# A change to a kernel

A Trainium2 kernel in raw Bass. Each change is traced through the code before it is run; then its result is given, and at the end why.

## The inputs

From the reference program:

~~~python
kernel_name = 'mk_conv_attn_hybrid_d2_conv_nhwc768_r4_7c8586'
~~~

The reference program's inputs, by name, type and shape:

~~~text
x: float32 [16, 16, 16, 192]
L0_conv_W1: float32 [192, 192]
L0_conv_b1: float32 [192]
L1_attn_ln_w: float32 [192]
L1_attn_ln_b: float32 [192]
L1_attn_W_hidden: float32 [768, 192]
L1_attn_b_hidden: float32 [768]
L1_attn_W_qk: float32 [32, 192]
L1_attn_b_qk: float32 [32]
L1_attn_gamma: float32 [2, 32]
L1_attn_beta: float32 [2, 32]
L1_attn_W_out: float32 [192, 384]
L1_attn_b_out: float32 [192]
L1_ffn_Wr: float32 [8, 192]
L1_ffn_Wi: float32 [8, 768, 192]
L1_ffn_bi: float32 [8, 768]
L1_ffn_Wo: float32 [8, 192, 768]
L1_ffn_bo: float32 [8, 192]
~~~

## The kernel

This version passes the check below. Parts that the changes do not touch are left out, as marked.

~~~python
from contextlib import ExitStack
import numpy as np
import concourse.bass as bass
from concourse import mybir
IMAGES, SIDE, D = 16, 16, 192
TOKENS = IMAGES * SIDE * SIDE
SEQ = SIDE * SIDE
P = 128
HALVES = SEQ // P
GROUPS = 32
GC = D // GROUPS
BLOCK = 3
BROWS = -(-SIDE // BLOCK)
FCH = 2 * BROWS * BLOCK * BLOCK
NFC = BROWS // 2
KC = 96
NKC = D // KC
HID = 2 * D
QK = 32
EXPERTS, FF = 8, 768
FCHUNKS = FF // P
KA = P
KB = D - P
BIAS_HI, BIAS_LO = KB, 96
KBB = BIAS_LO + 1
VR = HID + EXPERTS
SLICE = VR + HID
OUT_W = D + EXPERTS
assert 2 * KB == P and BIAS_LO > BIAS_HI
REGION = TOKENS + P
SPARE = EXPERTS * REGION
ID, WEIGHT, DATA = 0, 1, 2
ROW = DATA + D
WIDE = D + KB
ROWS_P = TOKENS // P
TWO = 2 * P
HALF_TILES = (2 * TOKENS + EXPERTS * (P - 1)) // P
PAIRS = (HALF_TILES - EXPERTS) // 2
SINGLES = HALF_TILES - 2 * PAIRS
MOE_TILES = PAIRS + SINGLES
assert TWO == SEQ and PAIRS % 2 == 1 and SINGLES >= EXPERTS
MAX_PAIRS = TOKENS // TWO
FIRST_TILES = 3
assert FIRST_TILES % 2 == 1 and FIRST_TILES < PAIRS
assert 2 * (TOKENS - 2 * SEQ) - EXPERTS * (TWO - 1) > FIRST_TILES * TWO
LN_EPS = 1e-5
SCALED = IMAGES - 4
X_GROUPS = (1, 1, 2, 4, 8)
assert sum(X_GROUPS) == IMAGES
_WIDTHS = [("ident", P), ("ones", P), ("before", P), ("fwd0", 2 * FCH), ("fwd1", 2 * FCH),
# ... lines 51 to 54 left out
CONST_AT, CONST_W = {}, 0
# ... lines 56 to 60 left out
    def put(name, a):
        lo, _ = CONST_AT[name]
        c[:a.shape[0], lo:lo + a.shape[1]] = a
# ... lines 64 to 102 left out
def wait(eng, sem, value):
    if isinstance(value, int) and value <= 0:
        return
    eng.wait_ge(sem, value)
def wait_alone(eng, sem, value, held):
    eng.wait_ge(held, 16)
    eng.wait_ge(sem, value)
class Chain:
    def __init__(self, eng, sem):
        self.eng, self.sem, self.count, self.extra = eng, sem, 0, 0
    def mark(self, ins):
        ins.then_inc(self.sem, 1)
        self.count += 1
    def wait(self):
        self.eng.wait_ge(self.sem, self.count + self.extra)
    def link(self, ins):
        self.mark(ins)
        self.wait()
def pipeline(eng, step, first, last, ahead, behind, unroll=1, parity=False, chain=None, per=0, upto=None, skip=0):
    assert not parity or unroll == 2
    def run(i, odd):
        step(i, odd) if parity else step(i)
    n = last + 1 - behind
    lo, hi = behind + 1 + skip, (n if upto is None else upto) - ahead
    hi -= (hi - lo) % unroll
    for i in range(first, lo):
        run(i, i % 2)
    with eng.Fori(lo, hi - unroll + 1, unroll) as i:
        if chain:
            start = chain.count
            chain.extra = (i - lo) * per
        for u in range(unroll):
            run(i + u if u else i, (lo + u) % 2)
    if chain:
        assert chain.count - start == per * unroll, (chain.count - start, per)
        chain.count = start + per * (hi - lo)
        chain.extra = 0
    for i in range(hi, last + 1):
        run(i, i % 2)
def build(nc, x, consts, w1, b1, ln_w, ln_b, w_hid, w_qk, b_hid, b_qk, b_i, gamma, beta, w_out, w_out_t, b_out, b_col, w_r,
          w_i, w_o, b_o, out):
    f32, f32r, i32, bf16 = mybir.dt.float32, mybir.dt.float32r, mybir.dt.int32, mybir.dt.bfloat16
    ALU, ACT, AX = mybir.AluOpType, mybir.ActivationFunctionType, mybir.AxisListType
    ds = bass.ds
    lists = nc.dram_tensor("lists", (SPARE + TWO, ROW), f32, kind="Internal").ap()
    ctx = ExitStack()
    with ctx:
        def sb(name, shape, dt=f32):
            return ctx.enter_context(nc.sbuf_tensor(name, shape, dt))
        def sem(name):
            return ctx.enter_context(nc.semaphore(name))
        const = sb("const", [P, CONST_W])
        def K(name, rows=P):
            lo, hi = CONST_AT[name]
            return const[0:rows, lo:hi]
        w_o_sb = sb("w_o_sb", [P, EXPERTS, FCHUNKS, D])
        X = sb("X", [P, IMAGES * HALVES, D])
# ... lines 160 to 202 left out
        hT = sb("hT", [P, 2, FCHUNKS, TWO])
# ... lines 204 to 252 left out
        tile_expert = sb("tile_expert", [1, MOE_TILES], i32)
# ... lines 254 to 260 left out
        LATE = 3
        late = we_all[:, EXPERTS - LATE:EXPERTS, :].rearrange("p e f -> p (e f)")
        late_at = [0]
        def late_buffer(width, rows=P):
            at = late_at[0]
            late_at[0] += width
            assert late_at[0] <= LATE * 2 * FF
            return late[0:rows, at:at + width]
# ... lines 269 to 275 left out
        b_i_sb = sb("b_i_sb", [P, EXPERTS * FCHUNKS])
        b_o_sb = sb("b_o_sb", [P, EXPERTS, D])
        slot_rows = conv_only[:, 0:4 * slot_width].rearrange("p (b t c) -> p b t c", b=2, t=2)
        meta = sb("meta", [P, MOE_TILES, 2, 2], i32)
        sA_hi, sA_lo, sB = nA_hi, nA_lo, nB
        y_at = CONST_AT["fwd0"][0]
        assert y_at + 4 * D <= CONST_AT["inv1c"][1]
        y_sb = const[:, y_at:y_at + 4 * D].rearrange("p (b t c) -> p b t c", b=2, t=2)
        y_row = sb("y_row", [P, 2, 2], i32)
        y_id = sb("y_id", [P, 2, 2], i32)
        no_offset = sb("no_offset", [P, 2], i32)
        ps = ctx.enter_context(nc.psum_tensor("ps", [P, 8, 512], f32))
        ps_coef = ps[0:KC, 0:2, 0:NFC * FCH]
        ps_mix = ps[:, 2:4, :].rearrange("p b (k c) -> p (b k) c", c=256)[0:FCH, 0:NFC, 0:D]
        ps_conv = ps[:, 4, 0:HALVES * D].rearrange("p (t c) -> p t c", c=D)
        ps_gsum, ps_gsq = ps[:, 5, 0:GROUPS], ps[:, 6, 0:GROUPS]
        ps_nT = ps[:, 0, :].rearrange("p (k n) -> p k n", k=2)
        ps_z = ps[0:QK, 1, 0:SEQ]
        ps_sim = ps[:, 1, :].rearrange("p (t n) -> p t n", t=HALVES)
        ps_v = ps[:, 2:4, 0:HID]
# ... lines 296 to 299 left out
        ps_rows_before = ps[:, 7, 384:384 + EXPERTS]
        ps_rows_all = ps[:, 7, 448:448 + EXPERTS]
        ps_table = [ps[0:1, 5, 0:2 * P], ps[0:1, 7, 0:2 * P], ps[0:1, 7, 2 * P:4 * P]]
        prep_at = np.cumsum([0, HID, QK, 2 * EXPERTS, HID // P * EXPERTS]).tolist()
        ps_b_hid, ps_b_qk = ps[0:KBB, 7, 0:HID], ps[0:KBB, 7, prep_at[1]:prep_at[2]]
        ps_sums = ps[:, 7, prep_at[2]:prep_at[3]].rearrange("p (n e) -> p n e", n=2)
        ps_out_r = ps[:, 7, prep_at[3]:prep_at[4]].rearrange("p (c e) -> p c e", e=EXPERTS)
        ps_h = ps[:, 0:FCHUNKS // 2, :].rearrange("p b (c n) -> p b c n", c=2)
        ps_sT = ps[:, 3, :].rearrange("p (k n) -> p k n", k=2)
        ps_y = ps[:, 7, 0:2 * D].rearrange("p (t c) -> p t c", c=D)
        ld_const, ld_rest, ld_w1, ld_attn, ld_exp = (sem(f"ld_{n}") for n in ("const", "rest", "w1", "attn", "exp"))
        ld_x = [sem(f"ld_x{n}") for n in range(len(X_GROUPS))]
        ld_hid, ld_prep, wide_done, prep_ps, prep_done = (
            sem(n) for n in ("ld_hid", "ld_prep", "wide_done", "prep_ps", "prep_done"))
        ld_wi, id_done = sem("ld_wi"), [sem(f"id_done_{n}") for n in ("even", "odd")]
        we_hi_done, we_done = sem("we_hi_done"), sem("we_done")
        hi_done, parts_done = sem("hi_done"), sem("parts_done")
        nT_hi_done, nB_bias_done = sem("nT_hi_done"), sem("nB_bias_done")
        bf_set = sem("bf_set")
        ones_set = sem("ones_set")
        dve_self, pool_self = sem("dve_self"), sem("pool_self")
        gsum_in, gsum_done = sem("gsum_in"), sem("gsum_done")
        xc_done, sq_done = sem("xc_done"), sem("sq_done")
        gsq_in, gsq_done, grs_done, xn_done = sem("gsq_in"), sem("gsq_done"), sem("grs_done"), sem("xn_done")
# ... lines 324 to 347 left out
        rows_in = [sem(f"rows_in_{n}") for n in ("even", "odd")]
        twin_done = sem("twin_done")
        sT_ps, sT_done, meta_done, h_ps, h_done, y_ps, y_read, added = (
            sem(n) for n in ("sT_ps", "sT_done", "meta_done", "h_ps", "h_done",
                             "y_ps", "y_read", "added"))
        y_done = [sem(f"y_done_{n}") for n in ("even", "odd")]
        block = ctx.enter_context(nc.Block())
        CONV = dict(first=-4, last=IMAGES, ahead=4, behind=1, unroll=2, parity=True)
        ATTN = dict(first=-1, last=IMAGES, ahead=2, behind=1, unroll=2)
        MOE = dict(first=-1, last=MOE_TILES, ahead=1, behind=1, unroll=2, parity=True, upto=PAIRS)
        def rows_of(j):
            return 1 if isinstance(j, int) and j >= PAIRS else 2
        def added_before(j):
            if isinstance(j, int):
                return 32 * min(j, PAIRS) + 16 * max(j - PAIRS, 0)
            return j * 32
        def absent(i, n=IMAGES):
            return isinstance(i, int) and not 0 <= i < n
        def under_conv(i):
            return isinstance(i, int) and i == 0
        def tiles(i):
            return ds(i * HALVES, HALVES)
        def grouped(ap):
            return ap.rearrange("p t (g c) -> p t g c", c=GC)
        def over_channels(ap):
            return ap.unsqueeze(1).unsqueeze(3).broadcast_to((P, HALVES, GROUPS, GC))
        def pad_lists(eng, experts, done):
            eng.wait_ge(ends_done, 1)
            for e in experts:
                at = eng.value_load(list_end[0:1, e:e + 1], min_val=e * REGION, max_val=e * REGION + TOKENS)
                eng.dma_start(lists[ds(at, P), :], pad_rows[:, :]).then_inc(done, 16)
        @block.sync
        def _(sp):
            split = CONST_AT["ones"][1]
            sp.dma_start(const[:, 0:split], consts[:, 0:split]).then_inc(ld_const, 16)
            first = 0
            for n, (group, images) in enumerate(zip(ld_x, X_GROUPS)):
                here = slice(first * HALVES, (first + images) * HALVES)
                sp.dma_start(X[:, here, :], x[:, here, :]).then_inc(group, 16)
                first += images
                if n == 1:
# ... lines 389 to 403 left out
            sp.dma_start(b_out_sb[:, :], b_out.partition_broadcast(P)).then_inc(ld_attn, 16)
            sp.dma_start(b_o_sb[:, :, :], b_o.partition_broadcast(P)).then_inc(ld_attn, 16)
            for e in range(EXPERTS - LATE):
                sp.dma_start(we_all[:, e, :], w_i[:, e, :]).then_inc(ld_wi, 16)
            for e in range(EXPERTS):
                sp.dma_start(w_o_sb[:, e, :, :], w_o[:, e, :, :]).then_inc(ld_exp, 16)
            sp.wait_ge(pads_ready, 1)
            sp.dma_start(out[TOKENS:TOKENS + P, :], pad_rows[:, DATA:ROW]).then_inc(stored, 16)
# ... lines 412 to 414 left out
            def store(i):
                wait_alone(sp, t2_done, i + 1, ld_const)
                sp.dma_start(ov[:, tiles(i), :], X[:, tiles(i), :]).then_inc(stored, 16)
            sp.wait_ge(prep_done, 2)
            for e in range(EXPERTS - LATE, EXPERTS):
                sp.dma_start(we_all[:, e, :], w_i[:, e, :]).then_inc(ld_wi, 16)
            with sp.Fori(0, IMAGES) as i:
                store(i)
            def load_tile(j, odd):
                at = sp.value_load(tile_row[0:1, ds(j, 1)], min_val=0, max_val=SPARE)
                n = rows_of(j)
                sp.dma_start(slot_rows[:, odd, 0:n, 0:ROW],
                             lists[ds(at, n * P), :].rearrange("(p t) c -> p t c", t=n)).then_inc(rows_in[odd], 16)
            sp.wait_ge(tiles_done, 2)
            sp.wait_ge(scattered, 16 * 2 * HALVES * (IMAGES - 2))
# ... lines 430 to 432 left out
            def load_next(j, odd):
                wait_alone(sp, sT_ps, j - 1, ld_const)
                sp.wait_ge(meta_done, j - 1)
                load_tile(j, odd)
# ... lines 437 to 449 left out
        def _(pool):
# ... lines 451 to 458 left out
            chain.link(pool.memset(ln_b_wide, 0.0))
            pool.wait_ge(ld_const, 16)
            def widen():
                pool.wait_ge(ld_hid, 16 * 4)
                pool.wait_ge(ld_prep, 16 * 6)
                for row in (BIAS_HI, BIAS_LO):
                    pool.tensor_copy(ln_b_wide[:, :, row:row + 1], ln_sb[:, 1, :].unsqueeze(2))
                for k in range(NKC):
                    last = pool.tensor_scalar(b_wide[:, k, :], K("ones", KC), b_col_sb[:, k:k + 1], None, ALU.mult)
                last.then_inc(wide_done, 1)
            def set_up_lists():
                chain.link(pool.memset(pad_rows[:, :], 0.0))
                chain.link(pool.memset(no_offset[:, :], 0))
                chain.link(pool.memset(minus_half[:, :], -0.5))
                chain.link(pool.memset(next_ids[:, :], HALVES))
                pool.wait_ge(ld_rest, 16)
                chain.link(pool.tensor_copy(pad_rows[:, ID:ID + 1].bitcast(i32), K("pad_id")))
                pool.tensor_copy(list_at[:, :], K("list_base")).then_inc(pads_ready, 1)
                for rows in (row_a, row_b):
                    chain.link(pool.tensor_copy(rows[:, :, ID:ID + 1].bitcast(i32), K("ids").unsqueeze(2)))
                chain.link(pool.tensor_copy(before_bf[:, :], K("before")))
                pool.tensor_copy(ones_bf[:, :], K("ones")).then_inc(bf_set, 1)
                pool.wait_ge(bf_set, 1)
            def conv_step(i, odd):
                if isinstance(i, int) and i == IMAGES - 2:
                    set_up_lists()
                if not absent(i + 3):
                    wait(pool, xn_done, i + 2)
                    wait(pool, sq_done, i + 2)
                    wait_alone(pool, gmean_done, i + 4, ld_const)
                    pool.tensor_tensor(grouped(xc[:, 1 - odd, :, :]), grouped(X[:, tiles(i + 3), :]),
                                       over_channels(gmean[:, :]), ALU.subtract).then_inc(xc_done, 1)
                if isinstance(i, int) and i == 0:
                    widen()
                if not absent(i + 2):
                    wait_alone(pool, grs_done, i + 3, ld_const)
                    wait(pool, coef_ps, i + 2)
                    pool.tensor_tensor(grouped(xn[:, :, :]), grouped(xc[:, odd, :, :]),
                                       over_channels(grs[:, :]), ALU.mult).then_inc(xn_done, 1)
            pipeline(pool, conv_step, **CONV)
            def attn_step(i):
                r = i - 1
                if not absent(r):
                    wait_alone(pool, u_var_done, r + 1, ld_const)
                    wait(pool, u_done, r)
                    pool.tensor_tensor(u_pow[:, :], u_var[:, :], minus_half[:, :], ALU.pow).then_inc(u_pow_done, 1)
                if not absent(i):
                    whole = X[:, tiles(i), :]
                    wait_alone(pool, sum_done, i + 1, ld_const)
                    pool.tensor_tensor(whole, whole, b_out_sb[:, :].unsqueeze(1).broadcast_to((P, HALVES, D)),
                                       ALU.add).then_inc(base_done, 1)
                if not absent(r):
                    wait(pool, scattered, r * (16 * 2 * HALVES))
                    for rows, ids_done in ((row_a, ids_a_done), (row_b, ids_b_done)):
                        ids = rows[:, :, ID:ID + 1].bitcast(i32)
                        pool.tensor_tensor(ids, ids, next_ids[:, :].unsqueeze(2), ALU.add).then_inc(ids_done, 1)
                    wait_alone(pool, row_a_done, r + 1, ld_const)
                    pool.tensor_copy(row_b[:, :, DATA:ROW], row_a[:, :, DATA:ROW]).then_inc(row_b_done, 1)
                    wait_alone(pool, ids_a_done, r + 1, ld_const)
                    pool.wait_ge(ids_b_done, r + 1)
                    pool.wait_ge(row_b_done, r + 1)
                    pool.wait_ge(weights_done, r + 1)
                    pool.wait_ge(slots_done, r + 1)
                    for c, rows in enumerate((row_a, row_b)):
                        for t in range(HALVES):
                            pool.indirect_dma_start(
                                out=lists, out_offset=bass.IndirectOffsetOnAxis(ap=slots[:, c, t:t + 1], axis=0),
                                in_=rows[:, t, :], in_offset=None).then_inc(scattered, 16)
            pool.wait_ge(ld_attn, 16 * 5)
            pipeline(pool, attn_step, **ATTN)
            pad_lists(pool, range(EXPERTS // 2, EXPERTS), padded_late)
            pool.wait_ge(stored, 16 * (IMAGES + 1))
            def add_rows(j, odd, nth):
                n = rows_of(j)
                pool.wait_ge(y_done[odd], nth)
                wait(pool, added, added_before(j))
                pool.tensor_tensor(y_id[:, odd, 0:n], y_row[:, odd, 0:n], no_offset[:, 0:n],
                                   ALU.add).then_inc(id_done[odd], 1)
                wait_alone(pool, id_done[odd], nth, ld_const)
                for t in range(n):
                    pool.indirect_dma_start(
                        out=out, out_offset=bass.IndirectOffsetOnAxis(ap=y_id[:, odd, t:t + 1], axis=0),
                        in_=y_sb[:, odd, t, :], in_offset=None, compute_op=ALU.add).then_inc(added, 16)
            for j in range(2):
                add_rows(j, j, 1)
            with pool.Fori(2, PAIRS // 2 + 1) as nth:
                for odd in range(2):
                    add_rows((nth - 1) * 2 + odd, odd, nth)
            for j in range(PAIRS - 1, MOE_TILES):
                add_rows(j, j % 2, j // 2 + 1)
        @block.scalar
        def _(act):
            act.dma_start(w1_sb[0:KC, :, :], w1).then_inc(ld_w1, 16)
            act.dma_start(w1_sb[KC:KC + 1, NKC - 1, :], b1).then_inc(ld_w1, 16)
            def normalise(i):
                wait(act, nT_ps, i)
                act.wait_ge(scales_done, 1 if isinstance(i, int) and i <= 2 else 2)
                for t in range(HALVES):
                    at = ds(i * HALVES + t, 1)
                    for dst, src in ((slice(0, D), slice(0, D)), (slice(D, WIDE), slice(KA, D))):
                        last = act.activation(normed[:, t, dst].unsqueeze(1), X[:, at, src], ACT.Identity,
                                              bias=n_bias[:, at], scale=n_scale[:, at])
                last.then_inc(normed_done, 1)
            def weight_high_parts():
                act.wait_ge(ld_hid, 16 * 4)
                for k in range(2):
                    by = ln_sb[:, 0, k:k + 1]
                    for here in (slice(0, HID), slice(VR, SLICE)):
                        act.activation(w_hi[:, k, here], hid_in[:, k, here], ACT.Copy, scale=by)
                    act.activation(w_qk_hi[:, k, :], w_qk_sb[:, k, :], ACT.Copy, scale=by)
                act.activation(w_hi[:, :, HID:VR], hid_in[:, :, HID:VR], ACT.Copy).then_inc(hi_done, 1)
            def bias_high_parts():
                act.wait_ge(parts_done, 1)
                act.wait_ge(prep_ps, 1)
                hi, lo = slice(BIAS_HI, BIAS_HI + 1), slice(BIAS_LO, BIAS_LO + 1)
                act.activation(w_lo[hi, 1, 0:HID], ps_b_hid[hi, :], ACT.Copy)
                act.activation(b_hi[lo, 0:HID].bitcast(f32r), ps_b_hid[lo, :], ACT.Copy)
                act.activation(w_qk_lo[hi, 1, :], ps_b_qk[hi, :], ACT.Copy)
                act.activation(b_qk_hi[lo, :].bitcast(f32r), ps_b_qk[lo, :], ACT.Copy).then_inc(bias_hi_done, 1)
            def gate_bias_high():
                act.wait_ge(prep_ps, 2)
                hi, lo = slice(BIAS_HI, BIAS_HI + 1), slice(BIAS_LO, BIAS_LO + 1)
                act.activation(w_lo[hi, 1, VR:SLICE], ps_b_hid[hi, :], ACT.Copy)
                act.activation(b_hi[lo, VR:SLICE].bitcast(f32r), ps_b_hid[lo, :], ACT.Copy).then_inc(bias_hi_done, 1)
# ... lines 583 to 602 left out
            def base_of(i):
                wait_alone(act, normed_done, i + 1, ld_const)
                for t in range(HALVES):
                    at = ds(i * HALVES + t, 1)
                    last = act.activation(X[:, at, :], X[:, at, :], ACT.Identity, bias=r_bias[:, at],
                                          scale=r_scale[:, at])
                last.then_inc(sum_done, 1)
            def attn_step(i):
# ... lines 611 to 635 left out
                if not absent(r):
                    wait(act, scattered, r * (16 * 2 * HALVES))
                    act.wait_ge(diff_done, r + 1)
                    act.activation(tanh_d[:, :], diff[:, :], ACT.Tanh, scale=0.5).then_inc(tanh_done, 1)
                    wait_alone(act, u_done, r + 1, ld_const)
                    for t in range(HALVES):
                        at = ds(r * HALVES + t, 1)
# ... lines 643 to 645 left out
            pipeline(act, attn_step, **ATTN)
            act.wait_ge(ld_wi, 16 * EXPERTS)
            act.wait_ge(tiles_done, 2)
            def moe_step(j, odd):
                if not absent(j + 1, MOE_TILES):
                    if isinstance(j, int) and j + 1 == FIRST_TILES:
                        act.wait_ge(tiles_done, 6)
                    e = act.value_load(tile_expert[0:1, ds(j + 1, 1)], min_val=0, max_val=EXPERTS - 1)
                    wait(act, h_ps, j * (FCHUNKS // 2))
                    for k in range(2):
                        here = slice(k * FF, (k + 1) * FF)
                        act.activation(we_hi[:, 1 - odd, here].unsqueeze(1), we_all[:, ds(e, 1), here],
                                       ACT.Copy).then_inc(we_hi_done, 1)
                if not absent(j, MOE_TILES):
                    n = rows_of(j) * P
                    e = act.value_load(tile_expert[0:1, ds(j, 1)], min_val=0, max_val=EXPERTS - 1)
                    for b in range(FCHUNKS // 2):
                        act.wait_ge(h_ps, j * (FCHUNKS // 2) + b + 1)
                        for c in range(2):
                            f = 2 * b + c
                            last = act.activation(hT[:, odd, f, 0:n].unsqueeze(1), ps_h[:, b, c, 0:n].unsqueeze(1),
                                                  ACT.Gelu, bias=b_i_sb[:, ds(e * FCHUNKS + f, 1)])
                        last.then_inc(h_done, 1)
                if not absent(j + 1, MOE_TILES):
                    n = rows_of(j + 1) * P
                    act.wait_ge(sT_ps, j + 2)
                    act.activation(sA_hi[:, 0:n], ps_sT[:, 0, 0:n], ACT.Copy)
                    act.activation(sB[:, 0:n], ps_sT[:, 1, 0:n], ACT.Copy).then_inc(sT_hi_done, 1)
            pipeline(act, moe_step, **MOE)
            act.wait_ge(added, added_before(MOE_TILES))
            act.wait_ge(stored, 16 * (IMAGES + 1))
        @block.vector
        def _(dve):
            chain = Chain(dve, dve_self)
            INV_GROUP = 1.0 / (SEQ * GC)
            def token_moments(i):
                for t in range(HALVES):
                    last = dve.bn_stats(stats[:, t, :], X[:, ds(i * HALVES + t, 1), :])
                dve.drain()
                for t in range(HALVES):
                    last = dve.bn_aggr(mom[:, t, :], stats[:, t, :])
                chain.link(last)
            def rsqrt(y, v, neg_half_v, work):
                chain.link(dve.tensor_scalar(y.bitcast(i32), v.bitcast(i32), -0.5, float(0x5F3759DF),
                                             ALU.mult, ALU.add))
                for n in range(3):
                    chain.link(dve.tensor_tensor(work, neg_half_v, y, ALU.mult))
                    chain.link(dve.tensor_tensor(work, work, y, ALU.mult))
                    last = dve.scalar_tensor_tensor(y, work, 1.5, y, ALU.add, ALU.mult)
                    if n < 2:
                        chain.link(last)
                return last
            def weight_low_parts():
                dve.wait_ge(hi_done, 1)
                for k in range(2):
                    by = ln_sb[:, 0, k:k + 1]
                    for here in (slice(0, HID), slice(VR, SLICE)):
                        dve.scalar_tensor_tensor(w_lo[:, k, here], hid_in[:, k, here], by, w_hi[:, k, here].bitcast(f32),
                                                 ALU.mult, ALU.subtract)
                    dve.scalar_tensor_tensor(w_qk_lo[:, k, :], w_qk_sb[:, k, :], by, w_qk_hi[:, k, :].bitcast(f32),
                                             ALU.mult, ALU.subtract)
                dve.tensor_tensor(w_lo[:, :, HID:VR], hid_in[:, :, HID:VR], w_hi[:, :, HID:VR].bitcast(f32),
                                  ALU.subtract).then_inc(parts_done, 1)
            def bias_low_parts():
                dve.wait_ge(bias_hi_done, 1)
                dve.wait_ge(parts_done, 1)
                hi, lo = slice(BIAS_HI, BIAS_HI + 1), slice(BIAS_LO, BIAS_LO + 1)
                dve.tensor_tensor(w_lo[lo, 1, 0:HID], ps_b_hid[lo, :], b_hi[lo, 0:HID], ALU.subtract)
                dve.tensor_tensor(w_qk_lo[lo, 1, :], ps_b_qk[lo, :], b_qk_hi[lo, :], ALU.subtract)
                for row in (hi, lo):
                    dve.memset(w_lo[row, 1, HID:VR].bitcast(f32), 0.0)
                dve.tensor_copy(w_out_sb[:, :, D:OUT_W], ps_out_r)
                dve.tensor_copy(sums[:, :, :], ps_sums).then_inc(prep_done, 1)
                dve.wait_ge(prep_done, 1)
            def gate_bias_low():
                dve.wait_ge(bias_hi_done, 2)
                lo = slice(BIAS_LO, BIAS_LO + 1)
                dve.tensor_tensor(w_lo[lo, 1, VR:SLICE], ps_b_hid[lo, :], b_hi[lo, VR:SLICE],
                                  ALU.subtract).then_inc(prep_done, 1)
            def low_parts(i):
                wait_alone(dve, nT_hi_done, i + 1, ld_const)
                dve.tensor_tensor(nA_lo[:, :], ps_nT[:, 0, :], nA_hi.bitcast(f32), ALU.subtract)
                dve.tensor_tensor(nB[KB:P, :], ps_nT[KB:P, 1, :], nB[KB:P, :].bitcast(f32),
                                  ALU.subtract).then_inc(nT_done, 1)
# ... lines 730 to 798 left out
            def first_scales(lo, hi):
                mean, var, rs = moments[:, lo:hi, 0], moments[:, lo:hi, 1], rs1[:, lo:hi]
                v, neg, work = ln_var[:, lo:hi], ln_neg[:, lo:hi], ln_work[:, lo:hi]
                dve.tensor_scalar(neg, var, -0.5, -0.5 * LN_EPS, ALU.mult, ALU.add)
                chain.link(dve.tensor_scalar(v, var, LN_EPS, None, ALU.add))
                chain.link(rsqrt(rs, v, neg, work))
                chain.mark(dve.tensor_scalar(r_scale[:, lo:hi], rs, 1.0, None, ALU.add))
                chain.link(dve.tensor_tensor(a_scale[:, lo:hi], v, rs, ALU.mult))
                chain.link(dve.tensor_tensor(a_scale[:, lo:hi], a_scale[:, lo:hi], r_scale[:, lo:hi], ALU.mult))
                dve.scalar_tensor_tensor(r_bias[:, lo:hi], mean, -1.0, rs, ALU.mult, ALU.mult)
# ... lines 809 to 821 left out
            def conv_or_scales(i, odd):
                conv_step(i, odd)
                if isinstance(i, int) and i == 0:
                    weight_low_parts()
                if isinstance(i, int) and i == 1:
                    bias_low_parts()
                if isinstance(i, int) and i == SCALED:
                    first_scales(0, SCALED * HALVES)
                if isinstance(i, int) and i == SCALED + 1:
                    second_scales(0, SCALED * HALVES)
                if isinstance(i, int) and i == SCALED + 2:
                    gate_bias_low()
            pipeline(dve, conv_or_scales, **CONV, chain=chain, per=12)
            def query_key(i):
                dve.wait_ge(z_done, i + 1)
                for n, dst in enumerate((qT, kT)):
                    last = dve.tensor_scalar(dst[:, :], zT[:, :], gb_sb[:, n:n + 1], gb_sb[:, 2 + n:3 + n],
                                             ALU.mult, ALU.add)
                last.then_inc(qk_done, 1)
# ... lines 841 to 858 left out
            def weigh(r):
                both = logits[:, :, :].rearrange("p t e -> p (t e)").unsqueeze(1).broadcast_to(
                    (P, 2, HALVES * EXPERTS))
                chain.link(dve.tensor_tensor(picked[:, :, :], chosen[:, :, :], both, ALU.mult))
                chain.link(dve.tensor_reduce(top[:, :, :], picked[:, :, :].rearrange(
                    "p c (t e) -> p c t e", e=EXPERTS), AX.X, ALU.add))
                chain.mark(dve.tensor_tensor(diff[:, :], top[:, 0, :], top[:, 1, :], ALU.subtract))
            def count(r):
                dve.wait_ge(prefix_ps, r + 1)
                chain.link(dve.tensor_tensor(slot[:, 0, :], list_at[:, :], ps_rows_before, ALU.add))
                dve.tensor_tensor(slot[:, 1, :], slot[:, 0, :], in_first[:, :], ALU.add)
                dve.tensor_tensor(list_at[:, :], list_at[:, :], ps_rows_all, ALU.add).then_inc(prefix_read, 1)
            def place(r):
                wait_alone(dve, prefix_read, r + 1, ld_const)
                wait(dve, scattered, r * (16 * 2 * HALVES))
                both = slot[:, :, :].rearrange("p t e -> p (t e)").unsqueeze(1).broadcast_to(
# ... lines 875 to 904 left out
            def after_pairs(dst, firsts, limit):
                dve.tensor_scalar(used[:, 0, :], t_start[:, :], float(limit), None, ALU.min)
                chain.link(dve.tensor_scalar(used[:, 1, :], t_end[:, :], float(limit), None, ALU.min))
                chain.link(dve.tensor_tensor(used[:, 0, :], used[:, 1, :], used[:, 0, :], ALU.subtract))
                chain.link(dve.scalar_tensor_tensor(dst, used[:, 0, :], float(TWO), firsts, ALU.mult, ALU.add))
            def store_table(n, lo, hi, from_lo):
                here = slice(from_lo, from_lo + hi - lo)
                dve.tensor_scalar(tile_row[:, lo:hi], ps_table[n][:, here], float(SPARE), None,
                                  ALU.add).then_inc(tiles_done, 1)
                dve.tensor_scalar(tile_expert[:, lo:hi], ps_table[n][:, P + from_lo:P + from_lo + hi - lo],
                                  float(EXPERTS - 1), None, ALU.min).then_inc(tiles_done, 1)
                dve.wait_ge(tiles_done, 2 * n + 2)
            def first_table():
                make_table(list_earlier[:, :], K("list_base"), TWO - 1, 0, TWO, 0)
                after_pairs(list_first[:, :], K("list_base"), FIRST_TILES)
            def finish_tokens(r):
                dve.wait_ge(out_ps, r + 1)
                dve.wait_ge(base_done, r + 1)
                dve.tensor_tensor(X[:, tiles(r), :], X[:, tiles(r), :], ps_out[:, :, 0:D], ALU.add).then_inc(t2_done, 1)
                wait_alone(dve, t2_done, r + 1, ld_const)
                token_moments(r)
                wait(dve, u_pow_done, r)
                dve.tensor_scalar(u_neg[:, :], mom[:, :, 1], -0.5, -0.5 * LN_EPS, ALU.mult, ALU.add)
                dve.tensor_scalar(u_var[:, :], mom[:, :, 1], LN_EPS, None, ALU.add).then_inc(u_var_done, 1)
                dve.tensor_tensor(mean_left[:, :], moments[:, tiles(r), 0], mom[:, :, 0], ALU.subtract)
                dve.tensor_tensor(both_parts[:, :, :], ps_out[:, :, D:OUT_W], from_base[:, :, :],
                                  ALU.add).then_inc(out_read, 1)
            def logits_of_base(i):
                dve.wait_ge(v_done, i + 1)
                wait(dve, out_read, i)
                for t in range(HALVES):
                    a = a_scale[:, ds(i * HALVES + t, 1)]
                    last = dve.scalar_tensor_tensor(from_base[:, t, :], ps_vr[:, t, HID:VR], a, r_bias_out,
                                                    ALU.mult, ALU.add)
                last.then_inc(l1_done, 1)
            def logits_of_tokens(r):
                wait_alone(dve, out_read, r + 1, ld_const)
                for t in range(HALVES):
                    last = dve.scalar_tensor_tensor(logits[:, t, :], r_sum, mean_left[:, t:t + 1], both_parts[:, t, :],
                                                    ALU.mult, ALU.add)
                chain.link(last)
            def scale_tokens(r):
                wait_alone(dve, u_pow_done, r + 1, ld_const)
                work = newton[:, 0:HALVES]
                chain.link(dve.tensor_tensor(work, u_neg[:, :], u_pow[:, :], ALU.mult))
                chain.link(dve.tensor_tensor(work, work, u_pow[:, :], ALU.mult))
                wait(dve, row_a_done, r)
                chain.link(dve.scalar_tensor_tensor(u_scale[:, :], work, 1.5, u_pow[:, :], ALU.add, ALU.mult))
                dve.scalar_tensor_tensor(u_bias[:, :], mom[:, :, 0], -1.0, u_scale[:, :],
                                         ALU.mult, ALU.mult).then_inc(u_done, 1)
                wait(dve, tanh_done, r)
                dve.tensor_tensor(diff[:, :], diff[:, :], u_scale[:, :], ALU.mult).then_inc(diff_done, 1)
# ... lines 957 to 996 left out
            def moe_step(j, odd):
                if not absent(j + 1, MOE_TILES):
                    n = rows_of(j + 1)
                    dve.wait_ge(rows_in[1 - odd], (j + odd) * 8 + 16)
                    dve.tensor_copy(slot_rows[:, 1 - odd, 0:n, ROW:], slot_rows[:, 1 - odd, 0:n, DATA + KA:ROW]
                                    ).then_inc(twin_done, 1)
                    e = dve.value_load(tile_expert[0:1, ds(j + 1, 1)], min_val=0, max_val=EXPERTS - 1)
                    for k in range(2):
                        here = slice(k * FF, (k + 1) * FF)
                        wait_alone(dve, we_hi_done, 2 * j + 3 + k, ld_const)
                        last = dve.tensor_tensor(we_lo[:, 1 - odd, here].unsqueeze(1), we_all[:, ds(e, 1), here],
                                                 we_hi[:, 1 - odd, here].bitcast(f32).unsqueeze(1), ALU.subtract)
                    last.then_inc(we_done, 1)
                if not absent(j + 1, MOE_TILES):
                    n = rows_of(j + 1)
                    wait_alone(dve, sT_hi_done, j + 2, ld_const)
                    dve.tensor_tensor(sA_lo[:, 0:n * P], ps_sT[:, 0, 0:n * P], sA_hi[:, 0:n * P].bitcast(f32),
                                      ALU.subtract)
                    dve.tensor_tensor(sB[KB:P, 0:n * P], ps_sT[KB:P, 1, 0:n * P], sB[KB:P, 0:n * P].bitcast(f32),
                                      ALU.subtract).then_inc(sT_done, 1)
                    dve.tensor_copy(meta[:, ds(j + 1, 1), 0:n, :],
                                    slot_rows[:, 1 - odd, 0:n, ID:WEIGHT + 1].bitcast(i32).unsqueeze(1)).then_inc(meta_done, 1)
                if isinstance(j, int) and j == -1:
                    make_table(list_at[:, :], list_first[:, :], P, FIRST_TILES, TWO, 1)
                    after_pairs(single_first[:, :], list_first[:, :], PAIRS)
                    make_table(list_at[:, :], single_first[:, :], 0, 0, P, 2)
                if not absent(j - 1, MOE_TILES):
                    p = j - 1
                    n = rows_of(p)
                    e = dve.value_load(tile_expert[0:1, ds(p, 1)], min_val=0, max_val=EXPERTS - 1)
                    dve.wait_ge(y_ps, p + 1)
                    wait(dve, added, added_before(p - 1))
                    here = y_sb[:, 1 - odd, 0:n, :]
                    dve.tensor_tensor(here, ps_y[:, 0:n, :], b_o_sb[:, ds(e, 1), :].broadcast_to((P, n, D)),
                                      ALU.add).then_inc(y_read, 1)
                    dve.tensor_copy(y_row[:, 1 - odd, 0:n].unsqueeze(1), meta[:, ds(p, 1), 0:n, 0])
                    dve.wait_ge(y_read, p + 1)
                    for t in range(n):
                        w = meta[:, ds(p, 1), t, 1:2].bitcast(f32)
                        last = dve.tensor_scalar(y_sb[:, 1 - odd, t, :], y_sb[:, 1 - odd, t, :],
                                                 w.rearrange("p a b -> p (a b)"), None, ALU.mult)
                    last.then_inc(y_done[1 - odd], 1)
                if isinstance(j, int) and j == 0:
                    dve.wait_ge(table_ps, 2)
                    store_table(1, FIRST_TILES, PAIRS, FIRST_TILES)
                    store_table(2, PAIRS, MOE_TILES, 0)
            pipeline(dve, moe_step, **MOE, skip=2)
        @block.tensor
        def _(pe):
            pe.wait_ge(ld_const, 16)
            pe.wait_ge(ones_set, 4)
            def mm(dst, lhsT, rhs, start=True, stop=True):
                return pe.matmul(dst, lhsT, rhs, start=start, stop=stop)
            def turn_rows(dst, rows, here):
                pe.transpose(dst[:, 0, here], rows[:, 0:KA], K("ident"))
                return pe.transpose(dst[:, 1, here], rows[:, KA:WIDE], K("ident"))
            def turn_table(n):
                pe.wait_ge(table_in, n[-1] + 1)
                for m in n:
                    for c in range(2):
                        last = mm(ps_table[m][:, c * P:(c + 1) * P], table[:, m, c:c + 1], K("ident"))
                last.then_inc(table_ps, 1)
            def transpose_normed(i):
                pe.wait_ge(normed_done, i + 1)
                for t in range(HALVES):
                    here = slice(t * P, (t + 1) * P)
                    last = turn_rows(ps_nT, normed[:, t, :], here)
                last.then_inc(nT_ps, 1)
            def folded_bias(dst, source, bias):
                mm(dst, ln_b_wide[:, 0, :], source[:, 0, :], True, False)
                mm(dst, ln_b_wide[0:KB, 1, :], source[0:KB, 1, :], False, False)
                return mm(dst, K("bias_rows", 1), bias, False, True)
            def prepare_gate():
                pe.wait_ge(prep_done, 1)
                folded_bias(ps_b_hid, hid_in[:, :, VR:SLICE], b_hid_sb[:, VR:SLICE]).then_inc(prep_ps, 1)
# ... lines 1072 to 1086 left out
            def conv_step(i, odd):
# ... lines 1088 to 1107 left out
                if not absent(i + 4):
                    pe.wait_ge(gsum_in, i + 5)
                    wait(pe, gmean_done, i + 4)
                    mm(ps_gsum, K("ones"), gsum[:, :]).then_inc(gsum_done, 1)
                if isinstance(i, int) and i == IMAGES - 1:
                    transpose_normed(0)
# ... lines 1114 to 1117 left out
                if not absent(i):
# ... lines 1119 to 1122 left out
                    mm(ps_conv[:, 1, :], K("inv1b", FCH), mixed[:, 1, :], True, False)
                    mm(ps_conv[:, 1, :], K("inv1c", FCH), mixed[:, 2, :], False, True).then_inc(conv_ps, 1)
                if not absent(i + 3):
                    pe.wait_ge(gsq_in, i + 4)
                    wait(pe, grs_done, i + 3)
                    mm(ps_gsq, K("ones"), gsq[:, :]).then_inc(gsq_done, 1)
            pipeline(pe, conv_step, **CONV)
            pe.wait_ge(ld_attn, 16 * 5)
            pe.wait_ge(bf_set, 1)
            pe.wait_ge(prep_done, 2)
            def products(dst, hi, lo, columns, n_first, at=slice(0, SEQ)):
                wA, wB, wA_lo, wB_lo = hi[:, 0, columns], hi[:, 1, columns], lo[:, 0, columns], lo[0:KBB, 1, columns]
                pairs = ((wA, nA_hi[:, at]), (wA, nA_lo[:, at]), (wB, nB[:, at]), (wB_lo, nB_bias[:, at]),
                         (wA_lo, nA_hi[:, at]))
                for n, (w, x_part) in enumerate(pairs):
                    lhsT, rhs = (x_part, w) if n_first else (w, x_part)
                    last = mm(dst, lhsT, rhs, n == 0, n == len(pairs) - 1)
                return last
            def z_product(i):
                pe.wait_ge(nT_done, i + 1)
                pe.wait_ge(nB_bias_done, i + 1)
                products(ps_z, w_qk_hi, w_qk_lo, slice(0, QK), False).then_inc(z_ps, 1)
            def gates(c):
                return products(ps_gate[:, c, :], w_hi, w_lo, slice(VR + c * P, VR + (c + 1) * P), False)
            def attend(c):
                for t in range(HALVES):
                    last = mm(ps_av[:, c, :], v_sb[:, t, c * P:(c + 1) * P], attnT[:, t, :], t == 0, t == HALVES - 1)
                return last
            def attn_step(i):
# ... lines 1152 to 1174 left out
                if not absent(r):
                    pe.wait_ge(in_row_done, r + 1)
                    wait(pe, prefix_read, r)
                    mm(ps_rows_before, before_bf[:, :], in_row[:, :])
                    mm(ps_rows_all, ones_bf[:, :], in_row[:, :]).then_inc(prefix_ps, 1)
                if not absent(i + 1):
                    z_product(i + 1)
# ... lines 1182 to 1184 left out
                    for t in range(HALVES):
                        for c in range(HID // P):
                            last = mm(ps_out[:, t, :], gatedT[:, c, t * P:(t + 1) * P], w_out_sb[:, c, :],
                                      c == 0, c == HID // P - 1)
                    last.then_inc(out_ps, 1)
                if isinstance(i, int) and i == IMAGES - 1:
                    turn_table((0,))
            pipeline(pe, attn_step, **ATTN)
            pe.wait_ge(tiles_done, 2)
            def moe_step(j, odd):
                if not absent(j, MOE_TILES):
                    n = rows_of(j) * P
                    pe.wait_ge(we_done, j + 1)
                    pe.wait_ge(sT_done, j + 1)
                    e = None
                    for f in range(FCHUNKS):
                        if f == 3 and not absent(j - 1, MOE_TILES):
                            e = pe.value_load(tile_expert[0:1, ds(j - 1, 1)], min_val=0, max_val=EXPERTS - 1)
                        if f % 2 == 0:
                            wait(pe, h_done, (j - 1) * (FCHUNKS // 2) + f // 2 + 1)
                        a, b = (slice(k * FF + f * P, k * FF + (f + 1) * P) for k in range(2))
                        pairs = ((we_hi[:, odd, a], sA_hi[:, 0:n]), (we_hi[:, odd, a], sA_lo[:, 0:n]),
                                 (we_hi[:, odd, b], sB[:, 0:n]), (we_lo[:, odd, b], sB[:, 0:n]),
                                 (we_lo[:, odd, a], sA_hi[:, 0:n]))
                        for k, (w, x_part) in enumerate(pairs):
                            last = mm(ps_h[:, f // 2, f % 2, 0:n], w, x_part, k == 0, k == len(pairs) - 1)
                        if f % 2:
                            last.then_inc(h_ps, 1)
                if not absent(j + 1, MOE_TILES):
                    n = rows_of(j + 1)
                    pe.wait_ge(twin_done, j + 2)
                    for t in range(n):
                        here = slice(t * P, (t + 1) * P)
                        last = turn_rows(ps_sT, slot_rows[:, 1 - odd, t, DATA:], here)
                    last.then_inc(sT_ps, 1)
                if not absent(j - 1, MOE_TILES):
                    p = j - 1
                    if isinstance(j, int) and j == 1:
                        pe.wait_ge(ld_exp, 16 * EXPERTS)
                        pe.wait_ge(tiles_done, 6)
                    if absent(j, MOE_TILES):
                        e = pe.value_load(tile_expert[0:1, ds(p, 1)], min_val=0, max_val=EXPERTS - 1)
                    pe.wait_ge(h_done, (p + 1) * (FCHUNKS // 2))
                    wait(pe, y_read, p)
                    for t in range(rows_of(p)):
                        for f in range(FCHUNKS):
                            last = mm(ps_y[:, t, :], hT[:, 1 - odd, f, t * P:(t + 1) * P], w_o_sb[:, ds(e, 1), f, :],
                                      f == 0, f == FCHUNKS - 1)
                    last.then_inc(y_ps, 1)
                if isinstance(j, int) and j == 0:
                    turn_table((1, 2))
            pipeline(pe, moe_step, **MOE)
def kernel(x, L0_conv_W1, L0_conv_b1, L1_attn_ln_w, L1_attn_ln_b, L1_attn_W_hidden, L1_attn_b_hidden,
           L1_attn_W_qk, L1_attn_b_qk, L1_attn_gamma, L1_attn_beta, L1_attn_W_out, L1_attn_b_out,
           L1_ffn_Wr, L1_ffn_Wi, L1_ffn_bi, L1_ffn_Wo, L1_ffn_bo):
    import concourse.bacc as bacc
    from concourse.bass_utils import run_bass_kernel_spmd
    def packed(w, rows):
        w = np.asarray(w)
        w = w.reshape(*w.shape[:-1], w.shape[-1] // rows, rows)
        w = np.swapaxes(w, -3, -2)
        return np.ascontiguousarray(np.moveaxis(w, -1, 0))
    def columns(v):
        v = np.asarray(v)
        return np.ascontiguousarray(np.stack([v[0:KA], np.tile(v[KA:D], 2)], axis=1))
    def two_parts(w):
        w = np.swapaxes(np.asarray(w), -1, -2)
        low = w[..., KA:D, :]
        return np.stack([w[..., 0:KA, :], np.concatenate([low, low], axis=-2)], axis=-3)
# ... lines 1254 to 1276 left out
    aps = [nc.dram_tensor(f"in_{n}", a.shape, mybir.dt.from_np(a.dtype), kind="ExternalInput").ap()
           for n, a in arrays.items()]
    out = nc.dram_tensor("out_rows", (TOKENS + P, D), mybir.dt.float32, kind="ExternalOutput").ap()
# ... lines 1280 to 1285 left out
~~~

## The check

Each version is built for the chip and then run in the instruction-level simulator with its race detector on. The run must end, and the outputs must be finite and agree with the reference within bounds. A version can fail by a data race, a semaphore race, a deadlock, NaN or inf, wrong values, a read of memory that it has not written, or a refusal by the build. The simulator fills memory that was never written with NaN and refuses most reads of bytes that still belong to an earlier tile.

## Change 1, to the kernel above

~~~diff
--- before.py
+++ after.py
@@ -282,8 +282,8 @@
         assert y_at + 4 * D <= CONST_AT["inv1c"][1]
         y_sb = const[:, y_at:y_at + 4 * D].rearrange("p (b t c) -> p b t c", b=2, t=2)
         y_row = sb("y_row", [P, 2, 2], i32)
-        y_id = sb("y_id", [P, 2, 2], i32)
-        no_offset = sb("no_offset", [P, 2], i32)
+        weighted_b_o = sb("weighted_b_o", [P, 2, D])
+        waited = sb("waited", [1, 1], i32)
         ps = ctx.enter_context(nc.psum_tensor("ps", [P, 8, 512], f32))
         ps_coef = ps[0:KC, 0:2, 0:NFC * FCH]
         ps_mix = ps[:, 2:4, :].rearrange("p b (k c) -> p (b k) c", c=256)[0:FCH, 0:NFC, 0:D]
@@ -306,12 +306,12 @@
         ps_out_r = ps[:, 7, prep_at[3]:prep_at[4]].rearrange("p (c e) -> p c e", e=EXPERTS)
         ps_h = ps[:, 0:FCHUNKS // 2, :].rearrange("p b (c n) -> p b c n", c=2)
         ps_sT = ps[:, 3, :].rearrange("p (k n) -> p k n", k=2)
-        ps_y = ps[:, 7, 0:2 * D].rearrange("p (t c) -> p t c", c=D)
+        ps_y = ps[:, 6:8, 0:2 * D].rearrange("p b (t c) -> p b t c", c=D)
         ld_const, ld_rest, ld_w1, ld_attn, ld_exp = (sem(f"ld_{n}") for n in ("const", "rest", "w1", "attn", "exp"))
         ld_x = [sem(f"ld_x{n}") for n in range(len(X_GROUPS))]
         ld_hid, ld_prep, wide_done, prep_ps, prep_done = (
             sem(n) for n in ("ld_hid", "ld_prep", "wide_done", "prep_ps", "prep_done"))
-        ld_wi, id_done = sem("ld_wi"), [sem(f"id_done_{n}") for n in ("even", "odd")]
+        ld_wi, weighted_done = sem("ld_wi"), sem("weighted_done")
         we_hi_done, we_done = sem("we_hi_done"), sem("we_done")
         hi_done, parts_done = sem("hi_done"), sem("parts_done")
         nT_hi_done, nB_bias_done = sem("nT_hi_done"), sem("nB_bias_done")
@@ -468,7 +468,7 @@
                 last.then_inc(wide_done, 1)
             def set_up_lists():
                 chain.link(pool.memset(pad_rows[:, :], 0.0))
-                chain.link(pool.memset(no_offset[:, :], 0))
+                chain.link(pool.memset(waited[:, :], 0))
                 chain.link(pool.memset(minus_half[:, :], -0.5))
                 chain.link(pool.memset(next_ids[:, :], HALVES))
                 pool.wait_ge(ld_rest, 16)
@@ -532,12 +532,10 @@
                 n = rows_of(j)
                 pool.wait_ge(y_done[odd], nth)
                 wait(pool, added, added_before(j))
-                pool.tensor_tensor(y_id[:, odd, 0:n], y_row[:, odd, 0:n], no_offset[:, 0:n],
-                                   ALU.add).then_inc(id_done[odd], 1)
-                wait_alone(pool, id_done[odd], nth, ld_const)
+                pool.tensor_tensor(waited[:, :], waited[:, :], waited[:, :], ALU.add)
                 for t in range(n):
                     pool.indirect_dma_start(
-                        out=out, out_offset=bass.IndirectOffsetOnAxis(ap=y_id[:, odd, t:t + 1], axis=0),
+                        out=out, out_offset=bass.IndirectOffsetOnAxis(ap=y_row[:, odd, t:t + 1], axis=0),
                         in_=y_sb[:, odd, t, :], in_offset=None, compute_op=ALU.add).then_inc(added, 16)
             for j in range(2):
                 add_rows(j, j, 1)
@@ -1024,18 +1022,20 @@
                     p = j - 1
                     n = rows_of(p)
                     e = dve.value_load(tile_expert[0:1, ds(p, 1)], min_val=0, max_val=EXPERTS - 1)
+                    weights = [meta[:, ds(p, 1), t, 1:2].bitcast(f32).rearrange("p a b -> p (a b)") for t in range(n)]
+                    for t in range(n):
+                        last = dve.tensor_scalar(weighted_b_o[:, t, :].unsqueeze(1), b_o_sb[:, ds(e, 1), :], weights[t],
+                                                 None, ALU.mult)
+                    last.then_inc(weighted_done, 1)
+                    wait_alone(dve, weighted_done, p + 1, ld_const)
                     dve.wait_ge(y_ps, p + 1)
                     wait(dve, added, added_before(p - 1))
-                    here = y_sb[:, 1 - odd, 0:n, :]
-                    dve.tensor_tensor(here, ps_y[:, 0:n, :], b_o_sb[:, ds(e, 1), :].broadcast_to((P, n, D)),
-                                      ALU.add).then_inc(y_read, 1)
-                    dve.tensor_copy(y_row[:, 1 - odd, 0:n].unsqueeze(1), meta[:, ds(p, 1), 0:n, 0])
-                    dve.wait_ge(y_read, p + 1)
                     for t in range(n):
-                        w = meta[:, ds(p, 1), t, 1:2].bitcast(f32)
-                        last = dve.tensor_scalar(y_sb[:, 1 - odd, t, :], y_sb[:, 1 - odd, t, :],
-                                                 w.rearrange("p a b -> p (a b)"), None, ALU.mult)
-                    last.then_inc(y_done[1 - odd], 1)
+                        last = dve.scalar_tensor_tensor(y_sb[:, 1 - odd, t, :], ps_y[:, 1 - odd, t, :], weights[t],
+                                                        weighted_b_o[:, t, :], ALU.mult, ALU.add)
+                    last.then_inc(y_read, 1)
+                    dve.tensor_copy(y_row[:, 1 - odd, 0:n].unsqueeze(1), meta[:, ds(p, 1), 0:n, 0]
+                                    ).then_inc(y_done[1 - odd], 1)
                 if isinstance(j, int) and j == 0:
                     dve.wait_ge(table_ps, 2)
                     store_table(1, FIRST_TILES, PAIRS, FIRST_TILES)
@@ -1191,6 +1191,18 @@
                     turn_table((0,))
             pipeline(pe, attn_step, **ATTN)
             pe.wait_ge(tiles_done, 2)
+            def last_tile(j):
+                return isinstance(j, int) and j == MOE_TILES - 1
+            def output_product(p, odd, e):
+                if e is None:
+                    e = pe.value_load(tile_expert[0:1, ds(p, 1)], min_val=0, max_val=EXPERTS - 1)
+                pe.wait_ge(h_done, (p + 1) * (FCHUNKS // 2))
+                wait(pe, y_read, p - 1)
+                for t in range(rows_of(p)):
+                    for f in range(FCHUNKS):
+                        last = mm(ps_y[:, odd, t, :], hT[:, odd, f, t * P:(t + 1) * P], w_o_sb[:, ds(e, 1), f, :],
+                                  f == 0, f == FCHUNKS - 1)
+                last.then_inc(y_ps, 1)
             def moe_step(j, odd):
                 if not absent(j, MOE_TILES):
                     n = rows_of(j) * P
@@ -1198,7 +1210,7 @@
                     pe.wait_ge(sT_done, j + 1)
                     e = None
                     for f in range(FCHUNKS):
-                        if f == 3 and not absent(j - 1, MOE_TILES):
+                        if f == 3 and not absent(j - 1, MOE_TILES) and not last_tile(j):
                             e = pe.value_load(tile_expert[0:1, ds(j - 1, 1)], min_val=0, max_val=EXPERTS - 1)
                         if f % 2 == 0:
                             wait(pe, h_done, (j - 1) * (FCHUNKS // 2) + f // 2 + 1)
@@ -1217,20 +1229,13 @@
                         here = slice(t * P, (t + 1) * P)
                         last = turn_rows(ps_sT, slot_rows[:, 1 - odd, t, DATA:], here)
                     last.then_inc(sT_ps, 1)
-                if not absent(j - 1, MOE_TILES):
-                    p = j - 1
+                if not absent(j - 1, MOE_TILES) and not last_tile(j):
                     if isinstance(j, int) and j == 1:
                         pe.wait_ge(ld_exp, 16 * EXPERTS)
                         pe.wait_ge(tiles_done, 6)
-                    if absent(j, MOE_TILES):
-                        e = pe.value_load(tile_expert[0:1, ds(p, 1)], min_val=0, max_val=EXPERTS - 1)
-                    pe.wait_ge(h_done, (p + 1) * (FCHUNKS // 2))
-                    wait(pe, y_read, p)
-                    for t in range(rows_of(p)):
-                        for f in range(FCHUNKS):
-                            last = mm(ps_y[:, t, :], hT[:, 1 - odd, f, t * P:(t + 1) * P], w_o_sb[:, ds(e, 1), f, :],
-                                      f == 0, f == FCHUNKS - 1)
-                    last.then_inc(y_ps, 1)
+                    output_product(j - 1, 1 - odd, None if absent(j, MOE_TILES) else e)
+                if last_tile(j + 1):
+                    output_product(j, odd, None)
                 if isinstance(j, int) and j == 0:
                     turn_table((1, 2))
             pipeline(pe, moe_step, **MOE)
~~~

### Trace

1. The diff in order.
 - `y_id` and `no_offset` go; `weighted_b_o` [P,2,D] f32 and `waited` [1,1] i32 come.
 - `ps_y` grows from bank 7 to banks 6 and 7, indexed by parity.
 - `id_done` goes; `weighted_done` comes.
 - Pool: the memset targets `waited`; `add_rows` runs a dummy add and offsets the DMA by `y_row`.
 - DVE: bias times weight goes into `weighted_b_o`, then one `scalar_tensor_tensor` per t; `y_read` moves to the last of these, `y_done` to the `y_row` copy.
 - PE: `output_product` waits `y_read >= p - 1`; the product of tile MOE_TILES-2 moves one step earlier.

2. Shapes and engine rules. `ps[:, 6:8, 0:2 * D]` takes 384 of 512 columns in each bank and becomes [P,2,2,192], so each matmul output stays inside one bank. In the `scalar_tensor_tensor`, in0 is PSUM, in1 is SBUF and the scalar is a [P,1] fp32 pointer from `meta`. That is one PSUM tensor input, which the Trainium skill's PSUM page allows. Argument order matches `scalar_tensor_tensor(w_lo..., hid_in..., by, w_hi...)`. The bias product has [P,1,D] on both sides. The value is y*w + b*w, equal to the old (y+b)*w up to rounding. SBUF grows by about 1.5 KiB per partition; the total cannot be formed.

3. Who else owns bank 6? In the MoE, `ps_h` has banks 0 to 2, `ps_sT` bank 3, and `ps_table` banks 5 and 7. Bank 6 held `ps_gsq` and perhaps attention tensors from unprinted definitions. The first new write is at PE step 1, tile 0, slot 0. Before it PE waits `tiles_done >= 6`, which DVE reaches in its step 0 after all its attention instructions, and `h_done >= 3`, which ACT reaches after all of its own. Both in-order readers have passed their attention reads.

4. Bank 7 against the tables. `turn_table((1, 2))` writes bank 7 at PE step 0; DVE reads it in `store_table` up to `tiles_done` 6. Tile 1 uses slot 1, bank 7, at PE step 2, behind the step 1 wait for 6. Closed.

5. Is `y_read >= p - 1` enough? Tile 0: -1, no wait. Tile 1: 0, no wait. Tile 2 reuses bank 6 and waits for 1, meaning tile 0 is read. Tile p reuses tile p-2's bank and waits for p-1 reads, tiles 0 to p-2. One increment per tile comes after both t reads. DVE reading tile p-1 concurrently uses the other bank, so no collision.

6. The reordered tail; call the last tile J.
 - `last_tile` is true only for a Python integer. SINGLES is at least 8 and the loop ends before PAIRS, so steps J-1 to J+1 are unrolled.
 - Step J-1: h for tile J-1, transposes of J, `output_product(J-2, 1 - odd, e)`, then `output_product(J-1, odd, None)`, which loads its own e.
 - Step J: h for J; the product of J-1 and the e load are both skipped.
 - Step J+1: `output_product(J, 1 - odd, None)`, with 1-odd = J%2. The conditional never evaluates an undefined `e`.
 - Every tile is produced once and in order, so `y_ps` counts stay right.

7. Can the early product block? In step J-1 it waits `h_done >= 3J`. ACT gives these in its step J-1 from `h_ps` increments already issued by PE in that step. It also waits `y_read >= J-2`, from DVE step J-2, which needs ACT and PE step J-2 and `y_ps` J-2. The `sT_ps` for J was issued before the products, so ACT can finish. No cycle.

8. `hT` reuse. ACT writes tile j into slot j%2 after `h_ps >= 3j + b + 1`. PE read tile j-2 in step j-1, before those matmuls; the TensorE page says MATMULs complete in program order. At the tail, tile J overwrites the slot of J-2, read in step J-1. Tile J-1 sits in the other slot. Closed.

9. Is `meta` complete for the earlier read? Tile p is copied at DVE step p-1 and now read at step p+1 without first waiting `y_ps`. In step p, `twin_done` follows the copy, PE waits it, and DVE waits `sT_hi_done >= p+2`; that brings the copy's completion back. For tile J there is no such chain in step J, but step J waits `weighted_done >= J`, whose increment comes after the copy on DVE. Closed.

10. `weighted_b_o`. Written by one or two `tensor_scalar`, last one increments; `wait_alone(dve, weighted_done, p + 1, ld_const)` holds the read. Counts: tile 0 gives 1, a middle tile 100 gives 101, tile J gives J+1. For the next tile's overwrite, earlier reads precede it on the strictly FIFO VectorE, and the vector page says the next op starts after the pipe empties. For single tiles n=1 and slot t=1 is neither written nor read.

11. `y_sb` and `y_row`. DVE waits `added_before(p-1)`, so DMAs of tiles 0 to p-2 have finished before slot p%2 is rewritten; both writes come after that wait. The DMA reading `y_row` directly therefore has the same cover as `y_sb`. Does `y_done` on the `y_row` copy cover `y_sb`? The copy follows the `scalar_tensor_tensor`s on the in-order DVE, with the pipe emptied between ops. Each parity gets one increment per tile, so `nth` is unchanged: tiles 0 and 1 wait 1, tile 2 waits 2.

12. `added`. Pool waits `added_before(j)` before issuing tile j, so only that tile's DMAs are in flight, and consumers wait full sums. Accumulation onto the same `out` rows between tiles stays serial.

13. Could the dummy add race? `waited` is memset once under `chain.link`, then read and written each trip with no semaphore of its own. It is a [1,1] tensor on partition 0, so always the same Q7 core. The GPSIMD page places the hazard where a different core wrote the partitions, and says a core starts N+1 when its share of N is finished. The value stays 0 and feeds nothing. The DMA after it depends on the preceding Pool waits, not on its result. How strictly the detector treats this same-engine dependence remains the residual doubt.

14. Weighing. No count, bank or index was found wrong. The riskiest new access is PE writing `ps_y[:, odd]` while DVE may be reading the previous tile; `wait(pe, y_read, p - 1)` with separate banks closes it. Next come the unsemaphored `waited` update and the unformed space total. The forecast is that the version passes.

Verdict before the run: it passes the check (chance of passing: 80 in 100).

### Result

The version failed with a data race.

~~~text
RaceCondition: Single-core race (core 0)
READ(waited) without proper synchronization with prior op WRITE(waited) which is Pool instruction #205, but this READ is only synchronized with Pool instructions through #196.
Prior Instruction I-877 :  PL TensorTensor wait:S[y_done_even]>=1 out=[dt.int32@waited_set:[[1, 1], [1, 1]]] in=[dt.int32@waited_set:[[1, 1], [1, 1]], dt.int32@waited_set:[[1, 1], [1, 1]]] op=AluOpType.add 
Current Instruction I-886 :  PL TensorTensor wait:S[added]>=32 out=[dt.int32@waited_set:[[1, 1], [1, 1]]] in=[dt.int32@waited_set:[[1, 1], [1, 1]], dt.int32@waited_set:[[1, 1], [1, 1]]] op=AluOpType.add 
~~~

## Trying a fix

Step 13's residual doubt is the fault: I-886 of `add_rows` reads `waited`, which I-877, Pool instruction #205, wrote, while only #196 is synchronized. The dummy add lacks a semaphore. A repair must increment one and wait for it before the next add; a single semaphore counted `j + 1` suffices.

~~~diff
--- before.py
+++ after.py
@@ -312,5 +312,5 @@
         ld_hid, ld_prep, wide_done, prep_ps, prep_done = (
             sem(n) for n in ("ld_hid", "ld_prep", "wide_done", "prep_ps", "prep_done"))
-        ld_wi, weighted_done = sem("ld_wi"), sem("weighted_done")
+        ld_wi, weighted_done, waited_done = sem("ld_wi"), sem("weighted_done"), sem("waited_done")
         we_hi_done, we_done = sem("we_hi_done"), sem("we_done")
         hi_done, parts_done = sem("hi_done"), sem("parts_done")
@@ -533,5 +533,6 @@
                 pool.wait_ge(y_done[odd], nth)
                 wait(pool, added, added_before(j))
-                pool.tensor_tensor(waited[:, :], waited[:, :], waited[:, :], ALU.add)
+                pool.tensor_tensor(waited[:, :], waited[:, :], waited[:, :], ALU.add).then_inc(waited_done, 1)
+                wait_alone(pool, waited_done, j + 1, ld_const)
                 for t in range(n):
                     pool.indirect_dma_start(
~~~

Each add raises `waited_done` once, and tiles 0 to MOE_TILES - 1 are walked in order, so the count after tile j is `j + 1`, inside the loop too. The next add then follows a completed write. The semaphore total equals the passing kernel's. What remains is a hidden second fault, chiefly the direct `y_row` read or the `ps_y` banks; the traced orders make these unlikely. Chance of passing: 87 in 100.

The patched version failed with a data race.

~~~text
RaceCondition: Single-core race (core 0)
WRITE(weighted_b_o) without proper synchronization with prior op READ(weighted_b_o) which is DVE instruction #1556, but this WRITE is only synchronized with DVE instructions through #1555.
Prior Instruction I-4948 : DVE TensorScalarPtr wait:S[added]>=1072 out=[dt.float32@const_set+768:[[1553, 128], [1, 192]]] in=[dt.float32@ps_set+3584:[[4096, 128], [1, 192]], dt.float32@meta_set+149:[[160, 128], [1, 1]], dt.float32@weighted_b_o_set:[[384, 128], [1, 192]]] op0=AluOpType.mult reverse0=False op1=AluOpType.add reverse1=False apply_transpose=False is_tensor_scalar_addr=False is_scalar_tensor_tensor=True is_tensor_tensor_scan=False negate_second_output=False  update:S[y_read]++1
[cut]
~~~

### A second try, on top of the first

The first fault is gone: `waited` is no longer named, and another fault that it hid now shows. I-4948 reads `weighted_b_o` as DVE instruction #1556; the WRITE knows DVE only through #1555; its own line is cut. With PAIRS 31 and MOE_TILES 40, `added` 1072 is `added_before(36)`, so the read is tile 37's, in step 38. Earlier steps order it through `twin_done`, PE, `sT_ps`, ACT and `sT_hi_done`. Steps 39 and 40 skip these, since `absent(j + 1, MOE_TILES)` holds, so tile 38's `tensor_scalar` overwrites the buffer unordered. Step 10 trusted queue order. The change's bias product set it off. A repair must wait for tile p-1's last read, `y_read >= p`, before the product; that also covers tile 39.

~~~diff
--- before.py
+++ after.py
@@ -1025,4 +1025,5 @@
                     e = dve.value_load(tile_expert[0:1, ds(p, 1)], min_val=0, max_val=EXPERTS - 1)
                     weights = [meta[:, ds(p, 1), t, 1:2].bitcast(f32).rearrange("p a b -> p (a b)") for t in range(n)]
+                    wait(dve, y_read, p)
                     for t in range(n):
                         last = dve.tensor_scalar(weighted_b_o[:, t, :].unsqueeze(1), b_o_sb[:, ds(e, 1), :], weights[t],
~~~

The last reader of tile p-1 raises `y_read` to p, so the wait orders both buffer slots before the overwrite. Tile 0 needs no wait, and each awaited increment was issued earlier on the same queue, so no deadlock arises. The run already reached the last two tiles; what remains is a fault in that tail or a wrong value at the final comparison, and neither looks likely. Chance of passing: 90 in 100.

The patched version passed the check.

The run confirms both waits together; the patched version was not run on a chip. `wait(dve, y_read, p)` cures the fault of `weighted_b_o` and repeats an order that middle steps already had. Whether a chip would have written over values still being read there is not shown by the run. The first try's wait only quiets the check, since nothing uses the sum, and it adds more order than needed: it also holds the tile's DMAs behind the dummy add. "A repair must increment one" is too strict: dropping the add would also remove the race (not run). The second try's "must wait" is too strict as well: a wait in steps 39 and 40 alone would order the same overwrites (not run).

## Why change 1 failed

By both messages, a read after a write on Pool, or a write after a read on DVE, needs a wait or an explicit drain that covers the earlier access. Before the change the old add read `y_row` and `no_offset`, followed by its `id_done` wait, and `weighted_b_o` did not exist. For the dummy add only the checker objects: both adds use partition 0, hence one core, the linked memset leaves 0 and nothing uses the sum, so no result was at risk there.

The trace in hindsight. Step 13 asked the right question, left it as a residual doubt and weighed it wrongly. It relied on one core and an unused value, which bear on chip harm; the check looks for an ordering edge. The removed lines `.then_inc(id_done[odd], 1)` and `wait_alone(pool, id_done[odd], nth, ld_const)` were that edge, and the old add wrote neither of its inputs.

Step 10 was also too quick, and the run of the first try showed it. It closed the overwrite of `weighted_b_o` on FIFO order and an emptied pipe, though the Trainium skill's VectorE page says an instruction that is not held starts earlier. It did not ask which waits are left in steps J and J+1. Step 10 also counts a tile 100 that does not exist: the tiles run from 0 to 39; the count p + 1 itself holds. Step 11 used the same pipe claim, but its `y_done` placement stands in the patched version, which passed.

To carry over. When a semaphore link is removed from a repeated instruction, or a buffer that every trip reuses is added, check on Pool, VectorE or ScalarE whether a trip reads or overwrites what an earlier trip wrote, or overwrites what it read. If so, look for an increment on the instruction of the earlier access or on a later compute instruction of its engine (a DMA's increment, like `added` here, does not serve) and a wait that covers it before the later one, either directly or through other engines, or for an explicit drain between the two, even if the value is unused. Check the last trips separately, since conditionals there may drop the waits that ordered the middle ones.
